# How the pair weights are loaded and laid out for the matmuls: raw staging buffer, on-chip 32×32 block transposes, and their semaphores

A Trainium2 kernel in raw Bass, reviewed for correctness before it was run.

## The reference

~~~python
import numpy as np
import jax
import jax.numpy as jnp
def _softmax(x, axis=-1):
    return jax.nn.softmax(x, axis=axis)
def _gelu(x):
    return jax.nn.gelu(x, approximate=True)
def _silu(x):
    return jax.nn.silu(x)
def _sigmoid(x):
    return jax.nn.sigmoid(x)
def _layernorm(x, axis=-1, eps=1e-05):
    m = jnp.mean(x, axis=axis, keepdims=True)
    v = jnp.var(x, axis=axis, keepdims=True)
    return (x - m) / jnp.sqrt(v + eps)
def _scatter_add(tgt, idx, src, axis=0):
    return tgt.at[idx].add(src)
def _segment_sum(src, seg, n):
    return jax.ops.segment_sum(src, seg, n)
kernel_name = 'mk_rec_standalone_d1_rec_r8_047562'
def setup_inputs(seed: int=0):
    np.random.seed(seed)
    _w = jnp.asarray
    def _rec_inputs():
        import jax
        import jax.numpy as jnp
        _rk = jax.random.key(seed)
        r_x = -0.000521161 + 1.00038 * jax.random.normal(jax.random.fold_in(_rk, 1), (2048, 26, 32), jnp.float32)
        return r_x
    r_x = _rec_inputs()
    def _L0_rec_setup():
        import jax, jax.numpy as jnp
        import numpy as np
        FIELD_SIZE = 26
        EMBED_DIM = 32
        _I, _J = np.triu_indices(FIELD_SIZE, k=1)
        NUM_PAIRS = _I.shape[0]
        key = jax.random.key(seed)
        k1, k2, k3 = jax.random.split(key, 3)
        B = 512
        x = jax.random.normal(k1, (B, FIELD_SIZE, EMBED_DIM), dtype=jnp.float32)
        W = jax.random.normal(k2, (NUM_PAIRS, EMBED_DIM, EMBED_DIM), dtype=jnp.float32) * (1.0 / np.sqrt(EMBED_DIM))
        b = jax.random.normal(k3, (NUM_PAIRS, EMBED_DIM), dtype=jnp.float32) * 0.01
        return {'x': x, 'W': W, 'b': b}
    _L0_rec_all = _L0_rec_setup()
    _L0_rec_in = {k: v for k, v in _L0_rec_all.items() if k in ('W', 'b')}
    del _L0_rec_all
    return {'r_x': r_x, 'L0_rec_W': _L0_rec_in['W'], 'L0_rec_b': _L0_rec_in['b']}
def reference(r_x, L0_rec_W, L0_rec_b):
    import jax
    import jax.numpy as jnp
    def _L0_rec_ref(x, W, b):
        import jax, jax.numpy as jnp
        import numpy as np
        FIELD_SIZE = 26
        EMBED_DIM = 32
        _I, _J = np.triu_indices(FIELD_SIZE, k=1)
        NUM_PAIRS = _I.shape[0]
        i_idx = jnp.asarray(_I)
        j_idx = jnp.asarray(_J)
        v_i = x[:, i_idx, :]
        v_j = x[:, j_idx, :]
        t = jnp.einsum('bpd,ped->bpe', v_i, W) + b[None, :, :]
        return t * v_j
    y = _L0_rec_ref(r_x, L0_rec_W, L0_rec_b)
    return y
_drawn_inputs = setup_inputs
def setup_inputs(seed=0):
    import zlib
    import numpy as np
    out = dict(_drawn_inputs(seed))
    spreads = {}
    factors = {'L0_rec_b': 5.587}
    for name, (base, spread) in spreads.items():
        noise = np.random.default_rng([zlib.crc32(name.encode()), seed]).standard_normal(out[name].shape)
        drawn = base * np.exp(spread * noise) if base else spread * noise
        out[name] = jnp.asarray(drawn.astype(out[name].dtype))
    for name, factor in factors.items():
        out[name] = (out[name] * factor).astype(out[name].dtype)
    return out
~~~

## The kernel before

This version gave wrong values:

~~~text
output 0 (2048, 325, 32): relative error 1.389e+00 (under 2e-2 is asked for); farthest at (1367, 49, 15): -13.123177528381348 for 9.506848335266113
~~~

~~~python
import concourse.bass as bass
from concourse import mybir
from contextlib import ExitStack
def pairwise_bilinear_kernel(nc: bass.Bass, x: bass.AP, W: bass.AP, b: bass.AP, out: bass.AP):
    fp32 = mybir.dt.float32
    bf16 = mybir.dt.bfloat16
    ALU = mybir.AluOpType
    ACT = mybir.ActivationFunctionType
    P = 128
    BATCH, F, D = x.shape
    PAIRS = F * (F - 1) // 2
    TILES = BATCH // P
    COLS = PAIRS * D
    ROWG = P // D
    XG = (F + ROWG - 1) // ROWG
    BANK = 512
    SLOTS = 4
    def npairs(i):
        return F - 1 - i
    x_col = [min(g * P, F * D - P) for g in range(XG)]
    row_group = [(i * D - x_col[i // ROWG]) // D for i in range(F)]
    first_pair = [sum(npairs(k) for k in range(i)) for i in range(F)]
    w_first = [sum(npairs(k) for k in range(i) if row_group[k] == row_group[i]) for i in range(F)]
    W_BLOCKS = max(w_first[i] + npairs(i) for i in range(F))
    VEC, GPS, TRN = "v", "g", "t"
    UNITS = [((i,), GPS if i in (3, 7, 11, 15) else VEC) for i in range(18)]
    UNITS.insert(12, ((), TRN))
    UNITS += [((18, 22), GPS), ((19, 23), VEC), ((20,), VEC), ((21,), VEC), ((24,), VEC)]
    assert len(UNITS) % SLOTS == 0
    NU = len(UNITS)
    vec_upto = [sum(o == VEC for _, o in UNITS[:u + 1]) for u in range(NU)]
    gps_upto = [sum(o == GPS for _, o in UNITS[:u + 1]) for u in range(NU)]
    mm_upto = [sum(o != TRN for _, o in UNITS[:u + 1]) for u in range(NU)]
    NV, NG, NM = vec_upto[-1], gps_upto[-1], mm_upto[-1]
    TU = UNITS.index(((), TRN))
    CHUNKS = [(0, 4), (4, 8), (8, 14), (14, F - 1)]
    NC = len(CHUNKS)
    chunk_of = {i: c for c, (lo, hi) in enumerate(CHUNKS) for i in range(lo, hi)}
    def last_unit(c):
        return max(u for u, (fields, _) in enumerate(UNITS) if any(chunk_of[i] == c for i in fields))
    x_rows = x.rearrange("(t p) f d -> t p (f d)", p=P)
    out_rows = out.rearrange("(t p) c e -> t p (c e)", p=P)
    BR = 104
    assert COLS % BR == 0
    BC = COLS // BR
    b_flat = b.rearrange("c e -> (c e)")
    parts_dram = nc.dram_tensor("bias_parts", [3, COLS], bf16, kind="Internal").ap()
    ctx = ExitStack()
    with ctx:
        def sb(name, shape, dt):
            return ctx.enter_context(nc.sbuf_tensor(name, shape, dt))
        def sem(name):
            return ctx.enter_context(nc.semaphore(name))
        x_sb = [sb(f"x_sb{h}", [P, F * D], fp32) for h in range(2)]
        xT = [sb(f"xT{h}", [P, XG * P], fp32) for h in range(2)]
        out_sb = [sb(f"out_sb{h}", [P, COLS], fp32) for h in range(2)]
        t_sb = [sb(f"t_sb{n}", [P, 2 * BANK], fp32) for n in range(2)]
        W_sb = sb("W_sb", [P, W_BLOCKS * D], fp32)
        bias_rows = sb("bias_rows", [P, COLS], bf16)
        ones = sb("ones", [P, P], bf16)
        ident = sb("ident", [P, P], fp32)
        b_sb = sb("b_sb", [BR, BC], fp32)
        b_rest = sb("b_rest", [BR, BC], fp32)
        b_parts = sb("b_parts", [BR, 3, BC], bf16)
        slot = [ctx.enter_context(nc.psum_tensor(f"slot{s}", [P, 2 * BANK], fp32)) for s in range(SLOTS)]
        x_in = [sem(f"x_in{h}") for h in range(2)]
        w_in = [sem(f"w_in{g}") for g in range(XG)]
        b_in = sem("b_in")
        b_split = sem("b_split")
        parts_out = sem("parts_out")
        bias_in = sem("bias_in")
        ones_set = sem("ones_set")
        ident_set = sem("ident_set")
        x_turned = sem("x_turned")
        xT_ready = sem("xT_ready")
        mm_done = sem("mm_done")
        vec_done = sem("vec_done")
        act_done = sem("act_done")
        gps_done = sem("gps_done")
        stored = [[sem(f"stored{h}_{c}") for c in range(NC)] for h in range(2)]
        block = ctx.enter_context(nc.Block())
        def later(n):
            return not isinstance(n, int) or n > 0
        def over_tiles(eng, tile_steps):
            for h in range(2):
                tile_steps(h, 0, h, True)
            with eng.Fori(1, TILES // 2 - 1) as k:
                for h in range(2):
                    tile_steps(k * 2 + h, k, h, True)
            for h in range(2):
                tile_steps(TILES - 2 + h, TILES // 2 - 1, h, h == 0)
        @block.sync
        def _(sp):
            sp.dma_start(b_sb[:, :], b_flat.rearrange("(r c) -> r c", r=BR)).then_inc(b_in, 16)
            for h in range(2):
                sp.dma_start(x_sb[h][:, :], x_rows[h, :, :]).then_inc(x_in[h], 16)
            sp.wait_ge(b_split, 4)
            sp.dma_start(parts_dram.rearrange("k (r c) -> r k c", r=BR), b_parts[:, :, :]).then_inc(parts_out, 16)
            sp.wait_ge(parts_out, 16)
            for q in range(ROWG):
                sp.dma_start(bias_rows[D * q:D * q + 3, :], parts_dram[:, :]).then_inc(bias_in, 16)
            def store(k, h):
                t = 2 * k + h
                ends = [last_unit(c) for c in range(NC)]
                steps = [(t * P * COLS + first_pair[lo] * D, t * NV + vec_upto[u], t * NG + gps_upto[u])
                         for (lo, _), u in zip(CHUNKS, ends)]
                if not isinstance(k, int):
                    for at, vec, gps in steps:
                        for value in (at * 4, vec, gps):
                            sp.compute_val(value)
                for c, (lo, hi) in enumerate(CHUNKS):
                    a, z = first_pair[lo] * D, first_pair[hi] * D
                    at, vec, gps = steps[c]
                    sp.wait_ge(vec_done, vec)
                    sp.wait_ge(gps_done, gps)
                    sp.dma_start(bass.AP(out.tensor, at, [[COLS, P], [1, z - a]]),
                                 out_sb[h][:, a:z]).then_inc(stored[h][c], 16)
            def next_load(t, h):
                sp.dma_start(x_sb[h][:, :], x_rows[t + 2, :, :]).then_inc(x_in[h], 16)
            for h in range(2):
                store(0, h)
                next_load(h, h)
            with sp.Fori(1, TILES // 2 - 1) as k:
                for h in range(2):
                    store(k, h)
                    next_load(k * 2 + h, h)
            for h in range(2):
                store(TILES // 2 - 1, h)
            for h in range(2):
                for c in range(NC):
                    sp.wait_ge(stored[h][c], 16 * (TILES // 2))
        @block.gpsimd
        def _(pool):
            nc.gpsimd.memset(ident[:, :], 0.0).then_inc(ident_set, 1)
            pool.wait_ge(ident_set, 1)
            nc.gpsimd.affine_select(out=ident[:, :], in_=ident[:, :], compare_op=ALU.not_equal, fill=1.0,
                                    base=0, pattern=[[-1, P]], channel_multiplier=1).then_inc(ident_set, 1)
            def tile_steps(t, k, h, more):
                pool.wait_ge(x_in[h], k * 16 + 16)
                if later(k):
                    for c in range(NC):
                        pool.wait_ge(stored[h][c], k * 16)
                for u, (fields, owner) in enumerate(UNITS):
                    if owner != GPS:
                        continue
                    n = gps_upto[u] - 1
                    pool.wait_ge(act_done, t * NG + gps_upto[u])
                    at = 0
                    for i in fields:
                        w = npairs(i) * D
                        a = first_pair[i] * D
                        last = nc.gpsimd.tensor_tensor(out_sb[h][:, a:a + w], t_sb[(h * NG + n) % 2][:, at:at + w],
                                                       x_sb[h][:, (i + 1) * D:F * D], ALU.mult)
                        at += w
                    last.then_inc(gps_done, 1)
            over_tiles(pool, tile_steps)
        @block.scalar
        def _(act):
            for i in range(F - 1):
                q, a, n = row_group[i], w_first[i] * D, npairs(i)
                p0 = first_pair[i]
                act.dma_start(W_sb[D * q:D * q + D, a:a + n * D].rearrange("d (c e) -> d c e", e=D),
                              W[p0:p0 + n, :, :].rearrange("c d e -> d c e")).then_inc(w_in[i // ROWG], 16)
            def turn_out(h, tile):
                act.wait_ge(x_turned, tile + 1)
                nc.scalar.activation(xT[h][:, :], slot[TU % SLOTS][:, 0:XG * P], ACT.Copy).then_inc(xT_ready, 1)
            turn_out(0, 0)
            def tile_steps(t, k, h, more):
                for u, (fields, owner) in enumerate(UNITS):
                    if owner == TRN and more:
                        turn_out(1 - h, t + 1)
                    if owner == GPS:
                        n = gps_upto[u] - 1
                        w = sum(npairs(i) for i in fields) * D
                        act.wait_ge(mm_done, t * NM + mm_upto[u])
                        if later(t) or n >= 2:
                            act.wait_ge(gps_done, t * NG + n - 1)
                        nc.scalar.activation(t_sb[(h * NG + n) % 2][:, 0:w], slot[u % SLOTS][:, 0:w],
                                             ACT.Copy).then_inc(act_done, 1)
            over_tiles(act, tile_steps)
        @block.vector
        def _(dve):
            nc.vector.memset(ones[:, :], 1.0).then_inc(ones_set, 1)
            dve.wait_ge(b_in, 16)
            nc.vector.tensor_copy(b_parts[:, 0, :], b_sb[:, :]).then_inc(b_split, 1)
            dve.wait_ge(b_split, 1)
            nc.vector.tensor_tensor(b_rest[:, :], b_sb[:, :], b_parts[:, 0, :], ALU.subtract).then_inc(b_split, 1)
            dve.wait_ge(b_split, 2)
            nc.vector.tensor_copy(b_parts[:, 1, :], b_rest[:, :]).then_inc(b_split, 1)
            dve.wait_ge(b_split, 3)
            nc.vector.tensor_tensor(b_parts[:, 2, :], b_rest[:, :], b_parts[:, 1, :], ALU.subtract).then_inc(b_split, 1)
            def tile_steps(t, k, h, more):
                dve.wait_ge(x_in[h], k * 16 + 16)
                free = set()
                for u, (fields, owner) in enumerate(UNITS):
                    if owner != VEC:
                        continue
                    dve.wait_ge(mm_done, t * NM + mm_upto[u])
                    at = 0
                    for i in fields:
                        if later(k) and chunk_of[i] not in free:
                            free.add(chunk_of[i])
                            dve.wait_ge(stored[h][chunk_of[i]], k * 16)
                        w = npairs(i) * D
                        a = first_pair[i] * D
                        last = nc.vector.tensor_tensor(out_sb[h][:, a:a + w], slot[u % SLOTS][:, at:at + w],
                                                       x_sb[h][:, (i + 1) * D:F * D], ALU.mult)
                        at += w
                    last.then_inc(vec_done, 1)
            over_tiles(dve, tile_steps)
        @block.tensor
        def _(pe):
            def turn_x(s, h):
                for g in range(XG):
                    last = nc.tensor.transpose(slot[s][:, g * P:(g + 1) * P], x_sb[h][:, x_col[g]:x_col[g] + P],
                                               ident[:, :])
                last.then_inc(x_turned, 1)
            pe.wait_ge(ident_set, 2)
            pe.wait_ge(x_in[0], 16)
            turn_x(TU % SLOTS, 0)
            pe.wait_ge(ones_set, 1)
            pe.wait_ge(bias_in, 16 * ROWG)
            def tile_steps(t, k, h, more):
                pe.wait_ge(xT_ready, t + 1)
                for u, (fields, owner) in enumerate(UNITS):
                    v = (u - SLOTS) % NU
                    tv = t if u >= SLOTS else t - 1
                    if u >= SLOTS or later(t):
                        if UNITS[v][1] == VEC:
                            pe.wait_ge(vec_done, tv * NV + vec_upto[v])
                        elif UNITS[v][1] == GPS:
                            pe.wait_ge(act_done, tv * NG + gps_upto[v])
                        elif more:
                            pe.wait_ge(xT_ready, tv + 2)
                    if owner == TRN:
                        if more:
                            pe.wait_ge(x_in[1 - h], k * 16 + 16 + 16 * h)
                            turn_x(u % SLOTS, 1 - h)
                        continue
                    at = 0
                    for i in fields:
                        q = row_group[i]
                        rows = slice(D * q, D * q + D)
                        bias = slice(D * q, D * q + 3)
                        if not later(t):
                            pe.wait_ge(w_in[i // ROWG], 16 * min(ROWG, F - 1 - i // ROWG * ROWG))
                        done = 0
                        w = npairs(i) * D
                        while done < w:
                            m = min(w - done, BANK - at % BANK)
                            ps = slot[u % SLOTS][:, at:at + m]
                            a = first_pair[i] * D + done
                            nc.tensor.matmul(ps, ones[bias, :], bias_rows[bias, a:a + m], start=True, stop=False)
                            a = w_first[i] * D + done
                            g = i // ROWG
                            last = nc.tensor.matmul(ps, xT[h][rows, g * P:(g + 1) * P], W_sb[rows, a:a + m],
                                                    start=False, stop=True)
                            done += m
                            at += m
                    last.then_inc(mm_done, 1)
            over_tiles(pe, tile_steps)
_INS = ['r_x', 'L0_rec_W', 'L0_rec_b']
def kernel(**inputs):
    import numpy as _np
    import concourse.bacc as _bacc
    from concourse import mybir as _mybir
    from concourse.bass_utils import run_bass_kernel_spmd as _run
    nc = _bacc.Bacc("TRN2", target_bir_lowering=False, num_devices=1)
    arrays, args = {}, []
    for name in _INS:
        a = _np.ascontiguousarray(inputs[name])
        arrays[f"in_{name}_dram"] = a
        args.append(nc.dram_tensor(f"in_{name}_dram", a.shape, _mybir.dt.from_np(a.dtype), kind="ExternalInput").ap())
    batch, _, dim = inputs['r_x'].shape
    shape = (batch, inputs['L0_rec_W'].shape[0], dim)
    out = nc.dram_tensor("out_0_dram", shape, _mybir.dt.float32, kind="ExternalOutput").ap()
    pairwise_bilinear_kernel(nc, *args, out)
    r = _run(nc, [arrays], core_ids=[0])
    return r.results[0]["out_0_dram"]
~~~

## The change

The reference contracts the last axis of `W[p, e, d]`, so the matmul's moving operand must hold d on partitions and (pair, e) along the free axis. The new version loads each weight block as stored, with e on partitions, into `W_raw`. The Vector engine then transposes every 32×32 block into `W_sb`, one instruction per row group. A single `w_in` count covers all the loads, and `w_turned` tells the Tensor engine that the weights are ready.

~~~diff
--- before.py
+++ after.py
@@ -55,17 +55,19 @@
         xT = [sb(f"xT{h}", [P, XG * P], fp32) for h in range(2)]
         out_sb = [sb(f"out_sb{h}", [P, COLS], fp32) for h in range(2)]
         t_sb = [sb(f"t_sb{n}", [P, 2 * BANK], fp32) for n in range(2)]
         W_sb = sb("W_sb", [P, W_BLOCKS * D], fp32)
+        W_raw = sb("W_raw", [P, W_BLOCKS * D], fp32)
         bias_rows = sb("bias_rows", [P, COLS], bf16)
         ones = sb("ones", [P, P], bf16)
         ident = sb("ident", [P, P], fp32)
         b_sb = sb("b_sb", [BR, BC], fp32)
         b_rest = sb("b_rest", [BR, BC], fp32)
         b_parts = sb("b_parts", [BR, 3, BC], bf16)
         slot = [ctx.enter_context(nc.psum_tensor(f"slot{s}", [P, 2 * BANK], fp32)) for s in range(SLOTS)]
         x_in = [sem(f"x_in{h}") for h in range(2)]
-        w_in = [sem(f"w_in{g}") for g in range(XG)]
+        w_in = sem("w_in")
+        w_turned = sem("w_turned")
         b_in = sem("b_in")
         b_split = sem("b_split")
         parts_out = sem("parts_out")
         bias_in = sem("bias_in")
@@ -158,10 +160,10 @@
         def _(act):
             for i in range(F - 1):
                 q, a, n = row_group[i], w_first[i] * D, npairs(i)
                 p0 = first_pair[i]
-                act.dma_start(W_sb[D * q:D * q + D, a:a + n * D].rearrange("d (c e) -> d c e", e=D),
-                              W[p0:p0 + n, :, :].rearrange("c d e -> d c e")).then_inc(w_in[i // ROWG], 16)
+                act.dma_start(W_raw[D * q:D * q + D, a:a + n * D].rearrange("e (c d) -> e c d", d=D),
+                              W[p0:p0 + n, :, :].rearrange("c e d -> e c d")).then_inc(w_in, 16)
             def turn_out(h, tile):
                 act.wait_ge(x_turned, tile + 1)
                 nc.scalar.activation(xT[h][:, :], slot[TU % SLOTS][:, 0:XG * P], ACT.Copy).then_inc(xT_ready, 1)
             turn_out(0, 0)
@@ -188,8 +190,13 @@
             dve.wait_ge(b_split, 2)
             nc.vector.tensor_copy(b_parts[:, 1, :], b_rest[:, :]).then_inc(b_split, 1)
             dve.wait_ge(b_split, 3)
             nc.vector.tensor_tensor(b_parts[:, 2, :], b_rest[:, :], b_parts[:, 1, :], ALU.subtract).then_inc(b_split, 1)
+            dve.wait_ge(w_in, 16 * (F - 1))
+            for q in range(ROWG):
+                n = max(w_first[i] + npairs(i) for i in range(F - 1) if row_group[i] == q) * D
+                rows = slice(D * q, D * q + D)
+                nc.vector.transpose(W_sb[rows, 0:n], W_raw[rows, 0:n]).then_inc(w_turned, 1)
             def tile_steps(t, k, h, more):
                 dve.wait_ge(x_in[h], k * 16 + 16)
                 free = set()
                 for u, (fields, owner) in enumerate(UNITS):
@@ -218,8 +225,9 @@
             pe.wait_ge(ident_set, 2)
             pe.wait_ge(x_in[0], 16)
             turn_x(TU % SLOTS, 0)
             pe.wait_ge(ones_set, 1)
+            pe.wait_ge(w_turned, ROWG)
             pe.wait_ge(bias_in, 16 * ROWG)
             def tile_steps(t, k, h, more):
                 pe.wait_ge(xT_ready, t + 1)
                 for u, (fields, owner) in enumerate(UNITS):
@@ -241,10 +249,8 @@
                     for i in fields:
                         q = row_group[i]
                         rows = slice(D * q, D * q + D)
                         bias = slice(D * q, D * q + 3)
-                        if not later(t):
-                            pe.wait_ge(w_in[i // ROWG], 16 * min(ROWG, F - 1 - i // ROWG * ROWG))
                         done = 0
                         w = npairs(i) * D
                         while done < w:
                             m = min(w - done, BANK - at % BANK)
~~~

## The check

The check is the build for the chip, then a run in the instruction-level simulator with its race detector on. The run must end, and the outputs must be finite and agree with the reference within bounds. The ways it can end:

A. it passes
B. a data race: two accesses to the same memory (SBUF, PSUM or DRAM) that nothing orders, a PSUM bank conflict among them
C. a semaphore race: a wait that different increments can meet, or an increment or clear that is not ordered with a wait and can change what the wait sees
D. deadlock or hang: instructions wait on each other for ever, whether the build finds the cycle, the simulator stops, or the run times out
E. NaN or inf turns up in an output or on the way
F. wrong values: finite, but they differ from the reference by more than the check allows
G. a read of memory that was never written or still holds another tile's data, or an access out of bounds
H. the build refuses the kernel: no space, an operand or instruction that the hardware rules do not allow, or a check of the builder such as low-precision accumulation
I. the chip stops the program with an error

## The review, before the run

**Layout.** The reference is `einsum('bpd,ped->bpe')`. The matmul computes `xT[rows].T @ W_sb[rows]` and contracts over partitions, so `W_sb[32q+d, 32c+e]` must equal `W[p,e,d]`.
- The load puts `W[p,e,d]` at `W_raw[32q+e, 32c+d]`.
- A transpose of each 32×32 block in its own place gives the required layout.
- The Trainium skill's VectorE page says a DVE transpose yields independently transposed 32×32 blocks, which is what is wanted here.
- Input and output shapes are both [32, 32·blocks].

**Does this explain the old error?** The old load had d and e exchanged, so only diagonal weights were right. With unit-variance products and bias variance near 0.003, the expected relative error is about sqrt(2·31/32 / 1.003) ≈ 1.39. The report says 1.389, so no second large fault is needed to explain it.

**Extents.** `row_group` is i%4 for i<24, and 2 for i=24 (`x_col[6]` = 704).
- Blocks per group are 90, 84, 79 and 72, and `W_BLOCKS` is 90.
- The transposes read 2880, 2688, 2528 and 2304 columns.
- Loads fill each group from column 0 without gaps, so nothing unwritten is read. Every `W_sb` column a matmul reads has been transposed.
- Row slices start at 0, 32, 64 and 96, with input and output on the same partitions.

**`w_in`.** 25 DMAs of 16 give 400. `dve.wait_ge(w_in, 16 * (F - 1))` waits for exactly 400, so no partial set of completions can meet it.

**`w_turned`.** Four transposes each add 1, and `pe.wait_ge(w_turned, ROWG)` waits for all four. That orders every `W_sb` write before every matmul, so removing the per-group waits is safe. `W_sb` and `W_raw` are never written again.

**Deadlock.**
- ACT issues all weight DMAs before its first wait.
- DVE sets `ones_set` and finishes all four `b_split` increments before it waits on `w_in`, so SP's bias path can advance.
- PE issues the first `turn_x` before it waits on `w_turned`, so ACT's `turn_out(0, 0)` can finish.
- No cycle exists.

**Space.** About 151 KB per partition, including the new 11,520 bytes. This is below the roughly 208 KiB that the skill's SBUF page calls usable.

**DMA shape.** The access patterns are the old ones with axes renamed, 32 contiguous fp32 per run. The build already accepted them.

**Unchanged paths, rechecked.**
- NV=18, NG=5, NM=23, NU=24.
- PE reuses a slot only after `vec_done`, `act_done` or `xT_ready` for the unit four earlier. Units 0–3 look back to units 20–23, all VEC.
- `t_sb` alternates by (t·5+n)%2. ACT waits for `gps_done` ≥ t·5+n−1, which covers the use two earlier.
- `x_sb[h]` is reloaded only after all of the tile's `vec_done` and `gps_done`.
- `out_sb` rewrites wait on `stored[h][c]` ≥ 16k.
- PE's `x_in` wait, `k*16+16+16*h`, is right for both halves.
- `Fori(1, 7)` plus the peeled pairs covers 16 tiles.

**PSUM.** Fields 18 and 22, and 19 and 23, share a bank but use disjoint columns. Each accumulation group closes before the next `start=True`, so clearing the written bits loses nothing. Each pair also uses one row group, which avoids two row tiles writing one bank.

**Numerics.** The transpose only moves fp32 values, and the product is an fp32 matmul. The bias is split into three bf16 parts whose sum restores it well within the bound.

**Least trusted place.** `nc.vector.transpose(W_sb[rows, 0:n], W_raw[rows, 0:n])`. It depends on the builder accepting fp32 and a wide [32, n] operand with blockwise meaning. Both dimensions are multiples of 32 and the dtypes match, so no stated rule is broken.

Chances: A 88, B 2, C 1, D 1, E 0.5, F 3, G 1, H 3, I 0.5.

Forecast: A

## The result

The version passed the check.

## Why

**Layout.** The reference is `einsum('bpd,ped->bpe')`, so d must lie on partitions. The load `W[p0:p0 + n, :, :].rearrange("c e d -> e c d")` puts `W[p,e,d]` at `W_raw[32q+e, 32c+d]`. Then `nc.vector.transpose(W_sb[rows, 0:n], W_raw[rows, 0:n])` turns each 32×32 block in its own place, giving `W_sb[32q+d, 32c+e]`, which is what the matmul contracts. Feeding `W_raw` straight to the matmul would repeat the earlier product.

The earlier version decides this. It named the axes `"c d e -> d c e"` but left the first W axis of each block on partitions, so the contraction ran over e. Only the diagonal of each block was right. The difference has variance 31·2/32 = 1.9375 against about 1.003 for the right answer with its bias, and sqrt(1.9375/1.003) is about 1.39. The tool printed 1.389e+00. The new version passes with only this area changed.

**Extents.** Row groups 0 to 3 hold 90, 84, 79 and 72 blocks. The line `n = max(w_first[i] + npairs(i) for i in range(F - 1) if row_group[i] == q) * D` therefore gives 2880, 2688, 2528 and 2304 columns, exactly what the loads fill. One transpose of all 128 rows over 2880 columns would have read `W_raw` bytes that no DMA wrote, for example columns 2304 to 2879 of partitions 96 to 127 (not run).

**Load count.** All 25 loads add 16 to one `w_in`, and `dve.wait_ge(w_in, 16 * (F - 1))` asks for 400, the whole sum. A row group draws its fields from nearly every value of `i // ROWG`, so the old per-`i // ROWG` semaphores did not match the new consumer. A wait for part of the sum on the shared semaphore could be met by increments from other loads still in flight (not run).

**Transposes against matmuls.** Four transposes each add 1 to `w_turned`, and `pe.wait_ge(w_turned, ROWG)` stands before `tile_steps`, so every `nc.tensor.matmul` comes after all four writes. Neither weight buffer is written again, so one wait replaces those removed from the field loop. Without it, matmuls could read `W_sb` too early (not run).

**Progress.** In the scalar block the 25 loads come before `turn_out(0, 0)`. In the vector block `ones_set` and all four `b_split` increments come before the wait on `w_in`. In the tensor block `turn_x(TU % SLOTS, 0)` comes before the wait on `w_turned`. Had the loads been placed after `turn_out(0, 0)` and the `w_turned` wait before the first `turn_x`, Scalar would wait for Tensor, Tensor for Vector, and Vector for Scalar's loads (not run).

**Space.** The buffers add up to about 151 KB per partition, `W_raw` included.

**Not settled.** No error figure for the passing run is printed, so the numerical margin is unknown. The pass shows that the build takes the wide fp32 transpose and that the simulator treats it blockwise. No run isolates the transposes, the load count or the `w_turned` wait.

## On a chip

The Trainium skill's VectorE page describes the Vector transpose as independent 32×32 blocks, but the one timing it lists is for bf16. How a chip handles fp32 operands of [32, 2304] to [32, 2880] therefore rests on nothing shown. The simulator pass also says nothing of how long the Tensor engine sits behind the 25 loads and four transposes.

## The review in hindsight

The review was right, with A at 88. Two steps decided it: it carried `W[p,e,d]` through load, block transpose and matmul index by index, and it computed the old error as "sqrt(2·31/32 / 1.003) ≈ 1.39", against a printed 1.389. The second step showed that the exchanged axes alone give the printed figure, so no second large fault was needed to explain it. The count of 400 and the four `w_turned` increments then closed the new semaphores.

It left its main doubt, the operand form of `nc.vector.transpose`, to the rules it knew, and said so. The run closed that for the build and the simulator.

One gap is real, though harmless: the unchanged paths it rechecked do not include the reuse of `xT`. `turn_out(1 - h, t + 1)` overwrites the half that the previous tile's matmuls read. It is ordered because `act.wait_ge(x_turned, tile + 1)` follows a `turn_x` that the Tensor engine issues after those matmuls, and that engine completes matmuls in program order.

## What to carry to other kernels

When a kernel is wrong by a relative error near 1.4, compute what an exchange of the contraction axes would give, but do not take the figure alone as proof: any output of the right size that is unrelated to the reference gives about the square root of 2. Renaming the axes on both sides of a `rearrange` pattern does not change which stored axis lands on partitions. When a staging buffer and an on-chip transpose are added, check each transpose's extent against what the loads wrote. Where several DMAs in flight together share one semaphore, wait for the full sum of their increments, and put one counted wait between the last transpose and the first consumer.
